# A change to a kernel

A Trainium2 kernel in raw Bass. Each change is traced through the code before it is run; then its result is given, and at the end why.

## The inputs

From the reference program:

~~~python
kernel_name = 'mk_conv_seq_d4_conv_nchw128_a60b3b'
~~~

The reference program's inputs, by name, type and shape:

~~~text
x: float32 [16, 128, 56, 56]
L0_conv_pos_w: float32 [128, 1, 3, 3]
L0_conv_pos_b: float32 [128]
L0_conv_ln1_g: float32 [128]
L0_conv_ln1_b: float32 [128]
L0_conv_qkv_w: float32 [128, 384]
L0_conv_qkv_b: float32 [384]
L0_conv_lepe_w: float32 [128, 1, 5, 5]
L0_conv_lepe_b: float32 [128]
L0_conv_wo_w: float32 [128, 128]
L0_conv_wo_b: float32 [128]
L0_conv_ln2_g: float32 [128]
L0_conv_ln2_b: float32 [128]
L0_conv_mlp_w1: float32 [128, 384]
L0_conv_mlp_b1: float32 [384]
L0_conv_mlp_w2: float32 [384, 128]
L0_conv_mlp_b2: float32 [128]
L1_conv_w_tm: float32 [4, 128, 3, 3]
L1_conv_b_tm: float32 [4]
L1_conv_w_tr: float32 [2, 128, 3, 3]
L1_conv_b_tr: float32 [2]
L1_conv_w_dcn: float32 [128, 128, 3, 3]
L1_conv_gn_gamma: float32 [128]
L1_conv_gn_beta: float32 [128]
L2_conv_w1: float32 [2, 8, 16, 16]
L2_conv_b1: float32 [2, 8, 16]
L2_conv_w2: float32 [2, 8, 16, 16]
L2_conv_b2: float32 [2, 8, 16]
L3_conv_w1: float32 [128, 1, 3, 3]
L3_conv_b1: float32 [128]
L3_conv_p1: float32 [128, 128, 1, 1]
L3_conv_pb1: float32 [128]
L3_conv_w2: float32 [128, 1, 3, 3]
L3_conv_b2: float32 [128]
L3_conv_p2: float32 [128, 128, 1, 1]
L3_conv_pb2: float32 [128]
~~~

## The kernel

This version passes the check below. Parts that the changes do not touch are left out, as marked.

~~~python
from contextlib import ExitStack, contextmanager
import concourse.bass as bass
from concourse import mybir
F32 = mybir.dt.float32
BF16 = mybir.dt.bfloat16
I32 = mybir.dt.int32
I16 = mybir.dt.int16
U32 = mybir.dt.uint32
ALU = mybir.AluOpType
ACT = mybir.ActivationFunctionType
AX = mybir.AxisListType
C = 128
# ... lines 13 to 16 left out
NCK = H // CH_ROWS
# ... lines 18 to 22 left out
def at(i):
    return START + i
# ... lines 25 to 35 left out
GROUPS = 3
# ... lines 37 to 47 left out
def sample_phase(nc, B, x_img, tables, d, out_img, peak_d):
    with ExitStack() as ctx:
# ... lines 50 to 71 left out
        smp = sb("smp", [TP, GROUPS, 3, C])
# ... lines 73 to 101 left out
        S = {n: sem(n) for n in names}
# ... lines 103 to 122 left out
        group = lambda b, t, g: (b * TILES + t) * GROUPS + g
# ... lines 124 to 147 left out
        def ring(q, j, t, g):
            n = (j * TILES + t) * GROUPS + g
            return n % NG, q * (2 * TILES * GROUPS // NG) + n // NG
# ... lines 151 to 205 left out
        def _(pool):
# ... lines 207 to 210 left out
            def period(p, q, j, tiles, table, fold):
                if tiles:
# ... lines 213 to 215 left out
                    for t in range(TILES):
                        rows = slice(0, rows_in(t))
                        for g in range(GROUPS):
# ... lines 219 to 226 left out
        def _(dve):
# ... lines 228 to 272 left out
            def lerp(p, q, j, t, g):
# ... lines 274 to 277 left out
                dve.wait_ge(S["turned"], at(n - GROUPS + 1))
# ... lines 279 to 309 left out
            def norm(f, j, k):
                px = slice(k * PIECE, (k + 1) * PIECE)
                dve.wait_ge(s_xin[k % 2], 32 * f + 16 * (k // 2) + 16)
                dve.sem_inc(S["issue"], 1)
                dve.scalar_tensor_tensor(out=img[:, j, px], in0=img[:, j, px], scalar=stat[:, 7:8], in1=xin[:, k % 2], op0=ALU.mult, op1=ALU.add).then_inc(S["gn"], 1)
# ... lines 315 to 350 left out
            def period(p, q, j, tiles, table, fold):
                f, o = p - 1, 1 - j
                for t in range(TILES):
# ... lines 354 to 378 left out
                    if fold and NORM_SLOT <= t < NORM_SLOT + 2:
                        for k in range(2):
                            norm(f, o, 2 * (t - NORM_SLOT) + k)
# ... lines 382 to 587 left out
                n = KXG[m][1] * H
                act.wait_ge(S["l1"], at(MX * f + m + 1))
                act.wait_ge(S["l2"], at(MX * f + m))
                act.activation(hid[:, 0, 0:n], p_fold[0][:, 0:n], ACT.Relu, bias=V["b1r"])
                act.activation(hid[:, 1, 0:n], p_fold[1][:, 0:n], ACT.Relu, bias=V["b1i"]).then_inc(S["relu1"], 1)
            def mix_value(f, p, m, table):
                n = KXG[m][1] * H
                if table:
                    act.wait_ge(S["offs"], at(p + 2))
                act.wait_ge(S["l2"], at(MX * f + m + 1))
                act.wait_ge(S["im"], at(MX * f + m))
                act.activation(val[:, 0, 0:n], p_prod[0][:, 0:n], ACT.Identity, bias=V["b2r"])
                act.activation(val[:, 1, 0:n], p_prod[1][:, 0:n], ACT.Identity, bias=V["b2i"]).then_inc(S["val"], 1)
            def store(f, j):
                act.wait_ge(S["prodc"], at(GR * (f + 1)))
                act.dma_start(out_img[bass.ds(f, 1)].rearrange("o c n -> (o c) n"), img[:, j, :]).then_inc(S["stored"], 16)
            def period(p, q, j, tiles, table, fold):
                f, o = p - 1, 1 - j
                for t in range(TILES):
                    if tiles:
                        copy_samples(p, j, t, 0)
                    if fold and MIX + 1 <= t < MIX + 1 + MX:
                        mix_value(f, p, t - MIX - 1, table)
                    if tiles:
                        copy_samples(p, j, t, 1)
                        copy_samples(p, j, t, 2)
                    if fold and t == 1:
                        root(f)
                    if table:
                        if t == 0:
                            pad(p + 1)
                        if ROWS_SLOT <= t < ROWS_SLOT + NCK:
                            copy_rows(p + 1, t - ROWS_SLOT)
                        for v in cells_at(t):
                            for u in range(2):
                                copy_cells(p + 1, 2 * v + u)
                    if fold and NORM_SLOT <= t < NORM_SLOT + 2:
                        for k in range(2):
                            positive(f, o, 2 * (t - NORM_SLOT) + k)
                    if fold:
                        for name, g in folds(t):
                            copy_turned(f, name, g)
                    if fold and MIX <= t < MIX + MX:
                        mix_relu(f, t - MIX)
                    if fold and t == END_SLOT:
                        store(f, o)
                    if tiles and t % CHUNK == CHUNK - 1:
                        result(p, j, t // CHUNK, CHUNK * TP, fold)
                    elif tiles and t == TILES - 1:
                        result(p, j, t // CHUNK, LAST, fold)
            pad(0)
            for c in range(NCK):
                copy_rows(0, c)
            for u in range(CELLS):
                copy_cells(0, u)
            over_periods(act, period)
            act.wait_ge(S["peak"], at(B))
            act.wait_ge(S["stored"], 16 * B + START)
            act.dma_start(peak_d, peak[:, 0:1]).then_inc(S["stored"], 16)
            act.wait_ge(S["stored"], 16 * B + 16 + START)
def pixel_bases():
    import numpy as np
    n = np.minimum(np.arange(TILES * TP), HW - 1).reshape(TILES, TP).T
    return np.stack([n // W + 1, n % W + 1], 2).astype(np.float32)
WIN = 8
NWIN = H // WIN
NW = NWIN * NWIN
WPX = WIN * WIN
HEADS = 4
HD = C // HEADS
TOPK = 4
DVE_TAPS = 16
LAST_TAPS = 10
DVE_TAPS3 = 4
# ... lines 662 to 667 stand in the diff
        sb = lambda name, shape, dt=F32: ctx.enter_context(nc.sbuf_tensor("at_" + name, shape, dt))
        ps = lambda name, shape, dt=F32: ctx.enter_context(nc.psum_tensor("at_" + name, shape, dt))
        sem = lambda name: ctx.enter_context(cleared_semaphore(nc, "at_" + name))
        ident = sb("ident", [C, C])
        mean_of = sb("mean_of", [C, C])
        vec = sb("vec", [C, len(VEC0)])
        taps3 = sb("taps3", [C, 9])
        taps5 = sb("taps5", [C, 25])
        diag3 = sb("diag3", [C, 9, C])
        diag5 = sb("diag5", [C, 25, C])
        wqkv = sb("wqkv", [C, 3 * C])
        wo = sb("wo", [C, C])
        w1 = sb("w1", [C, HID * C])
        w2 = sb("w2", [C, HID, C])
        eps = sb("eps", [C, 1])
        flat = sb("flat", [C, HW])
        padded = sb("padded", [C, HP, HP])
        x1 = sb("x1", [C, HW])
        dev = sb("dev", [C, HW])
        y = sb("y", [C, NW, WPX])
        kv = sb("kv", [C, NW, 2, WPX])
        vpad = sb("vpad", [C, H + 4, W + 4])
        oimg = sb("oimg", [C, HW])
        sq = sb("sq", [C, 2, CPX])
        ysum = sb("ysum", [C, NW])
        qm = sb("qm", [C, NW])
        km = sb("km", [C, NW])
        logit = sb("logit", [NW, NW])
        top = sb("top", [NW, 8])
        top_at = sb("top_at", [NW, 8], U32)
        chosen = sb("chosen", [1, NW * TOPK], U32)
        qz = sb("qz", [C, 2, NWIN, HEADS, WPX])
        qb = sb("qb", [C, 1])
        kvsel = sb("kvsel", [C, 2, 2, TOPK, WPX])
        prob = sb("prob", [C, 2, 2, TOPK * WPX])
        probT = sb("probT", [C, 2, 4, C])
        vT = sb("vT", [C, 2, 2, C])
        nmax = sb("nmax", [C, 2, 2])
        tot = sb("tot", [C, 2, 2])
        inv = sb("inv", [C, 2, 2])
        hid = sb("hid", [C, 2, HID, CPX])
        bank = [ps(f"bank{k}", [C, 512]) for k in range(8)]
        names = ("const zero log log2 posed tapped diag load padfree pad conv x1 mean dev sq var std rn y kv kcopy vcopy vpad ysum qkm qkmc logit lcopy "
                 "top topidx issue sel issue_pe q qz s vt vtc nb exp rec pn pt ptc pv oc lepe lepe2 qb wo x2 mean2 dev2 sq2 var2 std2 rn2 z "
                 "m1 gelu m2 fin stored chosen").split()
        S = {n: sem(n) for n in names}
        block = ctx.enter_context(nc.Block())
        def buf(odd, v):
            return (odd + v) % 2
        def each_row(engine, row):
            row(0, 0, True, False)
            with engine.Fori(0, (NWIN - 3) // 2) as j:
                row(2 * j + 1, 1, False, False)
                row(2 * j + 2, 0, False, False)
            row(NWIN - 2, 1, False, False)
            row(NWIN - 1, 0, False, True)
        def share(total, v):
            return total * v // NWIN
        def std1(c):
# ... lines 727 to 733 stand in the diff
            return {0: 0, 1: 1, 2: 0, 3: 0}.get(c, c - 2)
        def ck(c):
            return slice(c * CPX, (c + 1) * CPX)
        V = {n: vec[:, k:k + 1] for k, n in enumerate(VEC0)}
        @block.sync
        def _(sp):
            for dst, src in ((ident, w["ident"]), (mean_of, w["mean_of"]), (vec, w["vec0"]), (taps3, w["taps3"]), (taps5, w["taps5"]),
                             (wqkv, w["wqkv"]), (wo, w["wo"]), (w1, w["w1"]), (w2, w["w2"])):
                sp.dma_start(dst[:], src).then_inc(S["const"], 16)
            def load(b):
                sp.dma_start(flat[:], x_d[bass.ds(b, 1)].rearrange("o c n -> (o c) n")).then_inc(S["load"], 16)
            load(0)
            def serve(b, more):
                if more:
                    sp.wait_ge(S["padfree"], at(b + 1))
                    load(b + 1)
                sp.wait_ge(S["topidx"], at(b + 1))
                sp.dma_start(chosen[:].rearrange("o (w k) -> o w k", k=TOPK), top_at[:, 0:TOPK]).then_inc(S["chosen"], 16)
                sp.wait_ge(S["fin"], at(NCK * (b + 1)))
                sp.dma_start(out_img[bass.ds(b, 1)].rearrange("o c n -> (o c) n"), oimg[:]).then_inc(S["stored"], 16)
            with sp.Fori(0, B - 1) as b:
                serve(b, True)
            serve(B - 1, False)
            sp.wait_ge(S["stored"], 16 * B + START)
        @block.gpsimd
        def _(pool):
            pool.memset(vpad[:], 0.0).then_inc(S["zero"], 1)
            pool.memset(padded[:], 0.0).then_inc(S["zero"], 1)
            pool.memset(qz[:], 0.0).then_inc(S["zero"], 1)
            pool.memset(eps[:], LN_EPS).then_inc(S["zero"], 1)
            pool.sem_inc(S["sel"], START)
            pool.sem_inc(S["stored"], START)
            with pool.Fori(0, B) as b:
                pool.wait_ge(S["chosen"], 16 * b + 16)
                pool.wait_ge(S["vcopy"], at(NCK * (b + 1)))
                pool.sem_inc(S["issue"], 1)
                def row(r, odd, first, last):
                    for v in range(NWIN):
                        n = b * NW + r * NWIN + v
                        pool.wait_ge(S["vt"], at(n - 1))
                        pool.sem_inc(S["issue"], 1)
                        for k in range(TOPK):
                            src = pool.value_load(chosen[0:1, bass.ds(r * (NWIN * TOPK) + (v * TOPK + k), 1)], min_val=0, max_val=NW - 1)
                            copy = pool.tensor_copy(kvsel[:, buf(odd, v), :, k, :], kv[:, bass.ds(src, 1), :, :].rearrange("c o t p -> c (o t) p"))
                        copy.then_inc(S["sel"], 1)
                each_row(pool, row)
        @block.tensor
        def _(pe):
            for n in ("conv mean var kv qkm logit q s vt pt pv lepe lepe2 wo mean2 var2 m1 m2".split()):
                pe.sem_inc(S[n], START)
            pe.wait_ge(S["diag"], 34)
            pe.wait_ge(S["const"], 144)
            def conv(b, c):
                if c >= 2:
                    pe.wait_ge(S["x1"], at(NCK * b + c - 1))
                for k in range(DVE_TAPS3, 9):
                    last = pe.matmul(bank[c % 2][:, 0:CPX], diag3[:, k, :],
                                     padded[:, WIN * c + k // 3:WIN * c + k // 3 + WIN, k % 3:k % 3 + W], start=(k == DVE_TAPS3), stop=(k == 8))
                last.then_inc(S["conv"], 1)
            def mean(b, c):
                pe.wait_ge(S["x1"], at(NCK * b + c + 1))
                if c >= 2:
                    pe.wait_ge(S["dev"], at(NCK * b + c - 1))
                pe.matmul(bank[2 + c % 2][:, 0:CPX], mean_of[:], x1[:, ck(c)], start=True, stop=True).then_inc(S["mean"], 1)
            def var(b, c):
                pe.wait_ge(S["sq"], at(NCK * b + c + 1))
                if c >= 2:
                    pe.wait_ge(S["log"], at(NCK * b + c - 1))
                pe.matmul(bank[4 + c % 2][:, 0:CPX], mean_of[:], sq[:, c % 2, :], start=True, stop=True).then_inc(S["var"], 1)
            def keys_values(b, c):
                pe.wait_ge(S["y"], at(NCK * b + c + 1))
                if kv_before(c):
                    pe.wait_ge(S["vcopy"], at(NCK * b + kv_before(c)))
                    pe.wait_ge(S["vpad"], at(NCK * b + kv_before(c)))
# ... lines 808 to 810 left out
                last.then_inc(S["kv"], 1)
            def choose(b):
                pe.wait_ge(S["ysum"], at(NCK * (b + 1)))
                pe.wait_ge(S["vpad"], at(NCK * (b + 1)))
                for t in range(2):
                    last = pe.matmul(bank[t][:, 0:NW], wqkv[:, t * C:(t + 1) * C], ysum[:], start=True, stop=True)
                last.then_inc(S["qkm"], 1)
                pe.wait_ge(S["qkmc"], at(2 * b + 2))
                pe.matmul(bank[2][0:NW, 0:NW], qm[:], km[:], start=True, stop=True).then_inc(S["logit"], 1)
            def queries(b, r):
                pe.wait_ge(S["qz"], at(2 * (NCK * b + r)))
                pe.matmul(bank[0][:, 0:CPX], wqkv[:, 0:C], y[:, bass.ds(r * NWIN, NWIN), :], start=True, stop=True).then_inc(S["q"], 1)
            def scores(n, i, odd, v):
                pe.wait_ge(S["sel"], at(n + 1))
                pe.wait_ge(S["exp"], at(n - 1))
                for g in range(2):
                    last = pe.matmul(bank[1 + i][:, g * 256:(g + 1) * 256], qz[:, odd, v, 2 * g:2 * g + 2, :].rearrange("c h p -> c (h p)"),
                                     kvsel[:, i, 0, :, :].rearrange("c k p -> c (k p)"), start=True, stop=True)
                last.then_inc(S["s"], 1)
            def turn_values(n, i):
                pe.wait_ge(S["vtc"], at(n))
                for g in range(2):
                    last = pe.transpose(bank[3][:, g * C:(g + 1) * C],
                                        kvsel[:, i, 1, 2 * g:2 * g + 2, :].rearrange("c k p -> c (k p)"), ident[:])
                last.then_inc(S["vt"], 1)
            def turn_probs(n, i):
                pe.wait_ge(S["pn"], at(n + 1))
                pe.wait_ge(S["ptc"], at(n - 1))
                for kh in range(2):
                    for g in range(2):
                        last = pe.transpose(bank[4 + i][:, (2 * kh + g) * C:(2 * kh + g + 1) * C],
                                            prob[:, i, g, kh * C:(kh + 1) * C], ident[:])
                last.then_inc(S["pt"], 1)
            def weigh_values(n, i):
                pe.wait_ge(S["ptc"], at(n + 1))
                pe.wait_ge(S["vtc"], at(n + 1))
                pe.wait_ge(S["oc"], at(n))
                pe.sem_inc(S["issue_pe"], 1)
                for h in range(HEADS):
                    p = slice(HD * h, HD * (h + 1))
                    for kh in range(2):
                        last = pe.matmul(bank[6][p, 0:WPX], vT[:, i, kh, p], probT[:, i, 2 * kh + h // 2, h % 2 * WPX:(h % 2 + 1) * WPX],
                                         start=(kh == 0), stop=(kh == 1))
                last.then_inc(S["pv"], 1)
            def lepe(b, r, taps, first=False):
                for k in taps:
                    if k == DVE_TAPS and not first:
                        pe.wait_ge(S["tapped"], at(DVE_TAPS * (NCK * b + r - 1) + 1))
                    mm = pe.matmul(bank[7][:, 0:CPX], diag5[:, k, :], vpad[:, bass.ds(r * WIN + k // 5, WIN), k % 5:k % 5 + W],
                                   start=(k == DVE_TAPS), stop=(k == 24))
                    if k == 24:
                        mm.then_inc(S["lepe"], 1)
            def lepe_last(b, taps):
                for k in taps:
                    if k == LAST_TAPS:
                        pe.wait_ge(S["tapped"], at(DVE_TAPS * (NCK * (b + 1) - 1) + 1))
                    mm = pe.matmul(bank[7][:, 0:CPX], diag5[:, k, :], vpad[:, (NCK - 1) * WIN + k // 5:NCK * WIN + k // 5, k % 5:k % 5 + W],
                                   start=(k == LAST_TAPS), stop=(k == DVE_TAPS - 1))
                    if k == DVE_TAPS - 1:
                        mm.then_inc(S["lepe2"], 1)
            def out_proj(b, c):
                if c >= 2:
                    pe.wait_ge(S["x2"], at(NCK * b + c - 1))
                pe.matmul(bank[c % 2][:, 0:CPX], wo[:], oimg[:, ck(c)], start=True, stop=True).then_inc(S["wo"], 1)
            def mean2(b, c):
                pe.wait_ge(S["x2"], at(NCK * b + c + 1))
                if c >= 1:
                    pe.wait_ge(S["dev2"], at(NCK * b + c))
                pe.matmul(bank[2][:, 0:CPX], mean_of[:], dev[:, ck(c)], start=True, stop=True).then_inc(S["mean2"], 1)
            def var2(b, c):
                pe.wait_ge(S["sq2"], at(NCK * b + c + 1))
                if c >= 2:
                    pe.wait_ge(S["log2"], at(NCK * b + c - 1))
                pe.matmul(bank[3 + c % 2][:, 0:CPX], mean_of[:], sq[:, c % 2, :], start=True, stop=True).then_inc(S["var2"], 1)
# ... lines 885 to 891 stand in the diff
                last.then_inc(S["m1"], 1)
            def mlp_out(b, c):
                pe.wait_ge(S["gelu"], at(NCK * b + c + 1))
                if c >= 2:
                    pe.wait_ge(S["fin"], at(NCK * b + c - 1))
                for j in range(HID):
                    last = pe.matmul(bank[7 if c % 2 else 3][:, 0:CPX], w2[:, j, :], hid[:, c % 2, j, :], start=(j == 0), stop=(j == HID - 1))
                last.then_inc(S["m2"], 1)
            with pe.Fori(0, B) as b:
                pe.wait_ge(S["pad"], b + 1)
                for c in range(NCK + 2):
                    if c < NCK:
                        conv(b, c)
                    if c == 1:
                        pe.wait_ge(S["fin"], at(NCK * b))
                    if 1 <= c <= NCK:
                        mean(b, c - 1)
                    if c >= 2:
                        var(b, c - 2)
                    if c >= NCK - 1:
                        keys_values(b, c - (NCK - 1))
                for c in range(3, NCK):
                    keys_values(b, c)
                choose(b)
                pe.wait_ge(S["vcopy"], at(NCK * (b + 1)))
                pe.wait_ge(S["vpad"], at(NCK * (b + 1)))
                pe.sem_inc(S["issue"], 1)
                queries(b, 0)
                lepe(b, 0, range(DVE_TAPS, 25), first=True)
                pe.wait_ge(S["qz"], at(2 * NCK * b + 2))
                def row(r, odd, first, last):
                    for v in range(NWIN):
                        n = b * NW + r * NWIN + v
                        if v == 0 and not first:
                            pe.wait_ge(S["qz"], at(2 * (NCK * b + r + 1)))
                        scores(n, buf(odd, v), odd, v)
                        if not first or v >= 2:
                            weigh_values(n - 2, buf(odd, v))
                        turn_values(n, buf(odd, v))
                        if not first or v >= 1:
                            turn_probs(n - 1, buf(odd, v + 1))
                        if last and 1 <= v < NWIN - 1:
                            more = DVE_TAPS - LAST_TAPS
                            lepe_last(b, range(LAST_TAPS + more * (v - 1) // (NWIN - 2), LAST_TAPS + more * v // (NWIN - 2)))
                        if not last:
                            if v >= 1:
                                pe_taps = 25 - DVE_TAPS
                                lepe(b, r + 1, range(DVE_TAPS + pe_taps * (v - 1) // (NWIN - 1), DVE_TAPS + pe_taps * v // (NWIN - 1)))
                            if v == 3:
                                queries(b, r + 1)
                each_row(pe, row)
                n = NW * b + NW
                weigh_values(n - 2, 1)
                turn_probs(n - 1, 0)
                weigh_values(n - 1, 0)
                pe.wait_ge(S["oc"], at(NW * (b + 1)))
                for c in range(NCK + 2):
                    if c < NCK:
                        out_proj(b, c)
                    if 1 <= c <= NCK:
                        mean2(b, c - 1)
                    if c >= 2:
                        var2(b, c - 2)
                for c in range(NCK + 1):
                    if c < NCK:
                        mlp_in(b, c)
                    if c >= 1:
                        mlp_out(b, c - 1)
        @block.vector
        def _(dve):
            for n in ("posed tapped x1 dev rn y vpad ysum qkmc lcopy top topidx nb rec pn oc x2 dev2 rn2 z fin".split()):
                dve.sem_inc(S[n], START)
            dve.wait_ge(S["const"], 144)
            for k in range(9):
# ... lines 966 to 986 left out
            def norm(b, c):
                i = NCK * b + c + 1
                dve.wait_ge(S["std"], at(i))
                dve.tensor_tensor(dev[:, ck(c)], dev[:, ck(c)], std1(c), ALU.mult).then_inc(S["rn"], 1)
                dve.wait_ge(S["rn"], at(i))
                dve.tensor_scalar(y[:, NWIN * c:NWIN * (c + 1), :].rearrange("c v (r q) -> c v r q", q=WIN),
                                  dev[:, ck(c)].rearrange("c (r v q) -> c v r q", r=WIN, v=NWIN),
                                  V["ln1_g"], V["ln1_b"], ALU.mult, ALU.add).then_inc(S["y"], 1)
                dve.wait_ge(S["y"], at(i))
                dve.tensor_reduce(ysum[:, NWIN * c:NWIN * (c + 1)], y[:, NWIN * c:NWIN * (c + 1), :], AX.X, ALU.add).then_inc(S["ysum"], 1)
            def image_values(b, c):
                dve.wait_ge(S["vcopy"], at(NCK * b + c + 1))
                dve.tensor_scalar(vpad[:, WIN * c + 2:WIN * (c + 1) + 2, 2:W + 2].rearrange("c r (v q) -> c v r q", q=WIN),
                                  kv_bank(c, 1)[:, 0:CPX].rearrange("c (v r q) -> c v r q", r=WIN, q=WIN), V["v_b"], None, ALU.add).then_inc(S["vpad"], 1)
            def choose(b):
                dve.wait_ge(S["qkm"], at(b + 1))
                dve.tensor_scalar(qm[:], bank[0][:, 0:NW], 1.0 / WPX, V["q_b"], ALU.mult, ALU.add).then_inc(S["qkmc"], 1)
                dve.tensor_scalar(km[:], bank[1][:, 0:NW], 1.0 / WPX, V["k_b"], ALU.mult, ALU.add).then_inc(S["qkmc"], 1)
                dve.wait_ge(S["logit"], at(b + 1))
                dve.tensor_scalar(logit[:], bank[2][0:NW, 0:NW], QSCALE, None, ALU.mult).then_inc(S["lcopy"], 1)
                dve.wait_ge(S["lcopy"], at(b + 1))
                dve.sem_inc(S["issue"], 1)
                dve.max(top[:], logit[:]).then_inc(S["top"], 1)
                dve.wait_ge(S["top"], at(b + 1))
                dve.sem_inc(S["issue"], 1)
                dve.max_index(top_at[:], top[:], logit[:]).then_inc(S["topidx"], 1)
            def score_max(n, i):
                dve.wait_ge(S["s"], at(n + 1))
                dve.wait_ge(S["exp"], at(n - 1))
                dve.tensor_reduce(nmax[:, i, :], bank[1 + i][:].rearrange("c (g k) -> c g k", g=2), AX.X, ALU.max,
                                  negate=True).then_inc(S["nb"], 1)
            def normalise(n, i):
                dve.wait_ge(S["exp"], at(n + 1))
                dve.reciprocal(inv[:, i, :], tot[:, i, :]).then_inc(S["rec"], 1)
                dve.wait_ge(S["rec"], at(n + 1))
                for g in range(2):
                    last = dve.tensor_scalar(prob[:, i, g, :], prob[:, i, g, :], inv[:, i, g:g + 1], None, ALU.mult)
                last.then_inc(S["pn"], 1)
            def sums(r):
                return oimg[:, bass.ds(r * CPX, CPX)].rearrange("c (r w) -> c r w", w=W)
            def outputs(n, r, v, tapped):
                dve.wait_ge(S["pv"], at(n + 1))
                dve.wait_ge(S["tapped"], at(tapped))
                here = sums(r)[:, :, WIN * v:WIN * (v + 1)]
                dve.scalar_tensor_tensor(out=here, in0=bank[6][:, 0:WPX].rearrange("c (r q) -> c r q", q=WIN), scalar=V["lepe_b"],
                                         in1=here, op0=ALU.add, op1=ALU.add).then_inc(S["oc"], 1)
            def tap(b, r, k, v):
                if k == 0:
                    dve.wait_ge(S["lepe"], at(NCK * b + r + 1))
                else:
                    dve.wait_ge(S["tapped"], at(DVE_TAPS * (NCK * b + r) + k))
                    if v >= 2:
                        dve.wait_ge(S["oc"], at(NW * b + NWIN * r + v - 1))
                start = bank[7][:, 0:CPX].rearrange("c (r w) -> c r w", w=W) if k == 0 else sums(r)
                dve.scalar_tensor_tensor(out=sums(r), in0=vpad[:, bass.ds(r * WIN + k // 5, WIN), k % 5:k % 5 + W],
                                         scalar=taps5[:, k:k + 1], in1=start, op0=ALU.mult, op1=ALU.add).then_inc(S["tapped"], 1)
            def rest_of_taps(b, r):
                dve.wait_ge(S["lepe2"], at(b + 1))
                dve.wait_ge(S["tapped"], at(DVE_TAPS * (NCK * b + r) + LAST_TAPS))
                dve.wait_ge(S["oc"], at(NW * b + NWIN * r + NWIN - 2))
                dve.tensor_tensor(sums(r), sums(r), bank[7][:, 0:CPX].rearrange("c (r w) -> c r w", w=W), ALU.add)\
                   .then_inc(S["tapped"], DVE_TAPS - LAST_TAPS)
            def residual2(b, c):
                dve.wait_ge(S["wo"], at(NCK * b + c + 1))
                dve.scalar_tensor_tensor(out=dev[:, ck(c)], in0=bank[c % 2][:, 0:CPX], scalar=V["wo_b"], in1=x1[:, ck(c)],
                                         op0=ALU.add, op1=ALU.add).then_inc(S["x2"], 1)
            def deviation2(b, c):
                dve.wait_ge(S["mean2"], at(NCK * b + c + 1))
                dve.tensor_tensor(z[:, ck(c)], dev[:, ck(c)], bank[2][:, 0:CPX], ALU.subtract).then_inc(S["dev2"], 1)
            def norm2(b, c):
                i = NCK * b + c + 1
                dve.wait_ge(S["std2"], at(i))
                dve.tensor_tensor(z[:, ck(c)], z[:, ck(c)], std2(c), ALU.mult).then_inc(S["rn2"], 1)
                dve.wait_ge(S["rn2"], at(i))
                dve.tensor_scalar(z[:, ck(c)], z[:, ck(c)], V["ln2_g"], V["ln2_b"], ALU.mult, ALU.add).then_inc(S["z"], 1)
            def finish(b, c):
                dve.wait_ge(S["m2"], at(NCK * b + c + 1))
                dve.scalar_tensor_tensor(out=oimg[:, ck(c)], in0=bank[7 if c % 2 else 3][:, 0:CPX], scalar=V["mlp_b2"], in1=dev[:, ck(c)],
                                         op0=ALU.add, op1=ALU.add).then_inc(S["fin"], 1)
# ... lines 1066 to 1079 stand in the diff
                image_values(b, 1)
                for c in range(4, NCK):
                    norm(b, c)
                    image_values(b, c - 2)
                image_values(b, NCK - 2)
                image_values(b, NCK - 1)
                choose(b)
                dve.wait_ge(S["stored"], 16 * b + START)
                dve.sem_inc(S["issue"], 1)
                def row(r, odd, first, last):
                    for v in range(NWIN):
                        n = b * NW + r * NWIN + v
                        score_max(n, buf(odd, v))
                        taps = LAST_TAPS if last else DVE_TAPS
                        done, end = share(taps, v), share(taps, v + 1)
                        if v >= 2:
                            outputs(n - 2, r, v - 2, DVE_TAPS * (NCK * b + r) + done)
                        elif not first:
                            outputs(n - 2, r - 1, v - 2 + NWIN, DVE_TAPS * (NCK * b + r))
                        tap(b, r, done, v)
                        normalise(n, buf(odd, v))
                        for k in range(done + 1, end):
                            tap(b, r, k, v)
                    if last:
                        rest_of_taps(b, r)
                each_row(dve, row)
                for v in (NWIN - 2, NWIN - 1):
                    outputs(NW * b + NW - NWIN + v, NWIN - 1, v, DVE_TAPS * NCK * (b + 1))
                for c in range(NCK + 1):
                    if c < NCK:
# ... lines 1110 to 1116 stand in the diff
        @block.scalar
        def _(act):
            for n in ("sq std log log2 kcopy vcopy qz vtc exp ptc sq2 std2 gelu padfree".split()):
                act.sem_inc(S[n], START)
            act.wait_ge(S["zero"], 4)
            act.wait_ge(S["qb"], 1)
            act.wait_ge(S["const"], 144)
            z = y[:].rearrange("c w p -> c (w p)")
            def square(b, c):
                act.wait_ge(S["dev"], at(NCK * b + c + 1))
                if c >= 2:
                    act.wait_ge(S["var"], at(NCK * b + c - 1))
                act.activation(sq[:, c % 2, :], dev[:, ck(c)], ACT.Square).then_inc(S["sq"], 1)
            def log_var(b, c):
                act.wait_ge(S["var"], at(NCK * b + c + 1))
                act.activation(std1(c), bank[4 + c % 2][:, 0:CPX], ACT.Ln, bias=eps[:]).then_inc(S["log"], 1)
            def deviate(b, c):
                act.wait_ge(S["log"], at(NCK * b + c + 1))
                act.activation(std1(c), std1(c), ACT.Exp, scale=-0.5).then_inc(S["std"], 1)
            def copy_kv(b, c):
                act.wait_ge(S["kv"], at(NCK * b + c + 1))
                for t, s, bias in ((0, "kcopy", "k_b"), (1, "vcopy", "v_b")):
                    act.activation(kv[:, NWIN * c:NWIN * (c + 1), t, :], kv_bank(c, t)[:, 0:CPX].rearrange("c (v p) -> c v p", p=WPX),
                                   ACT.Identity, bias=V[bias]).then_inc(S[s], 1)
            def queries(b, r, heads, odd, first=False):
                act.wait_ge(S["q"], at(NCK * b + r + 1))
                act.wait_ge(S["s"], at(NW * b) if first else at(NW * b + NWIN * (r - 1)))
                for h in heads:
                    p = slice(HD * h, HD * (h + 1))
                    last = act.activation(qz[p, odd, :, h, :], bank[0][p, 0:CPX].rearrange("c (v p) -> c v p", p=WPX),
                                          ACT.Identity, bias=qb[p, :], scale=QSCALE)
                last.then_inc(S["qz"], 1)
            def exponent(n, i):
                act.wait_ge(S["nb"], at(n + 1))
                act.wait_ge(S["pt"], at(n - 1))
                for g in range(2):
                    last = act.activation(prob[:, i, g, :], bank[1 + i][:, g * 256:(g + 1) * 256], ACT.Exp,
                                          bias=nmax[:, i, g:g + 1], accum_out=tot[:, i, g:g + 1])
                last.then_inc(S["exp"], 1)
            def turned_values(n, i):
                act.wait_ge(S["vt"], at(n + 1))
                act.wait_ge(S["pv"], at(n - 1))
                act.activation(vT[:, i].rearrange("c g p -> c (g p)"), bank[3][:, 0:2 * C], ACT.Copy).then_inc(S["vtc"], 1)
            def copy_probs(n, i):
                act.wait_ge(S["pt"], at(n + 1))
                act.wait_ge(S["pv"], at(n - 1))
                act.activation(probT[:, i].rearrange("c g p -> c (g p)"), bank[4 + i][:], ACT.Copy).then_inc(S["ptc"], 1)
            def square2(b, c):
                act.wait_ge(S["dev2"], at(NCK * b + c + 1))
                if c >= 2:
                    act.wait_ge(S["var2"], at(NCK * b + c - 1))
                act.activation(sq[:, c % 2, :], z[:, ck(c)], ACT.Square).then_inc(S["sq2"], 1)
            def log_var2(b, c):
                act.wait_ge(S["var2"], at(NCK * b + c + 1))
                act.activation(std2(c), bank[3 + c % 2][:, 0:CPX], ACT.Ln, bias=eps[:]).then_inc(S["log2"], 1)
            def deviate2(b, c):
                act.wait_ge(S["log2"], at(NCK * b + c + 1))
                act.activation(std2(c), std2(c), ACT.Exp, scale=-0.5).then_inc(S["std2"], 1)
            def gelu(b, c):
                act.wait_ge(S["m1"], at(NCK * b + c + 1))
                if c >= 2:
                    act.wait_ge(S["m2"], at(NCK * b + c - 1))
                for j in range(HID):
                    last = act.activation(hid[:, c % 2, j, :], bank[4 + j][:, 0:CPX], ACT.Gelu, bias=V[f"mlp_b1_{j}"])
                last.then_inc(S["gelu"], 1)
            def pad(b):
                act.wait_ge(S["load"], 16 * b + 16)
                act.activation(padded[:, 1:H + 1, 1:W + 1], flat[:].rearrange("c (h w) -> c h w", w=W), ACT.Copy).then_inc(S["pad"], 1)
# ... lines 1185 to 1202 stand in the diff
                queries(b, 0, range(2, 4), 0, first=True)
                def row(r, odd, first, last):
                    for v in range(NWIN):
                        n = b * NW + r * NWIN + v
                        if not first or v >= 1:
                            copy_probs(n - 1, buf(odd, v + 1))
                        exponent(n, buf(odd, v))
                        turned_values(n, buf(odd, v))
                        if not last and v in (4, 5):
                            queries(b, r + 1, range(2 * v - 8, 2 * v - 6), 1 - odd)
                each_row(act, row)
                copy_probs(NW * b + NW - 1, 0)
                if more:
                    act.wait_ge(S["x1"], at(NCK * (b + 1)))
                    pad(b + 1)
                for c in range(1, NCK + 2):
                    if c <= NCK:
# ... lines 1220 to 1227 stand in the diff
            with act.Fori(0, B - 1) as b:
                image(b, True)
            image(B - 1, False)
VEC0 = ["pos_b", "ln1_g", "ln1_b", "q_b", "k_b", "v_b", "lepe_b", "wo_b", "ln2_g", "ln2_b", "mlp_b2", "mlp_b1_0", "mlp_b1_1", "mlp_b1_2"]
VEC2 = ["gamma", "beta", "b1r", "b1i", "b2r", "b2i"]
def transform_matrices():
    import numpy as np
    n = np.arange(W)
    root = np.sqrt(float(W))
    fw = np.zeros((2, W, KX, 2, 2))
    ang = 2 * np.pi * np.outer(n, np.arange(KX)) / W
    for r in range(2):
        fw[r, :, :, r, 0] = np.cos(ang) / root
        fw[r, :, :, r, 1] = -np.sin(ang) / root
    ang = 2 * np.pi * np.outer(n, n) / H
    co, si = np.cos(ang) / root, np.sin(ang) / root
    fh = np.zeros((H, 2, 2, H))
    fh[:, 0, 0], fh[:, 0, 1], fh[:, 1, 0], fh[:, 1, 1] = co, -si, si, co
    ih = np.zeros((2, H, H, 2))
    ih[0, :, :, 0], ih[0, :, :, 1], ih[1, :, :, 0], ih[1, :, :, 1] = co, si, -si, co
    iw = np.zeros((2, KX, 2, 2, W))
    ang = 2 * np.pi * np.outer(np.arange(KX), n) / W
    weight = np.full((KX, 1), 2.0)
    weight[0] = weight[-1] = 1.0
    sine = np.sin(ang)
    sine[0] = sine[-1] = 0.0
    for r in range(2):
        iw[r, :, 0, r] = weight * np.cos(ang) / root
        iw[r, :, 1, r] = -weight * sine / root
    f = lambda a, r, c: np.ascontiguousarray(a.reshape(r, c).astype(np.float32))
    return {"dft_fw": f(fw, 2 * W, 4 * KX), "dft_fh": f(fh, 2 * H, 2 * H), "dft_ih": f(ih, 2 * H, 2 * H), "dft_iw": f(iw, 4 * KX, 2 * W)}
Q8, Q4 = 127.0, 7.0
VEC3 = ["b1", "pb1", "b2", "pb2"]
def quantised_phase(nc, B, x_img, peak_d, w, out_img):
    with ExitStack() as ctx:
        sb = lambda name, shape, dt=F32: ctx.enter_context(nc.sbuf_tensor("qu_" + name, shape, dt))
        ps = lambda name, shape, dt=F32: ctx.enter_context(nc.psum_tensor("qu_" + name, shape, dt))
        ident = sb("ident", [C, C])
        vec = sb("vec", [C, len(VEC3)])
        V = {n: vec[:, k:k + 1] for k, n in enumerate(VEC3)}
        raw = {"w1": sb("raw_w1", [C, 9]), "p1": sb("raw_p1", [C, C]), "w2": sb("raw_w2", [C, 9]), "p2": sb("raw_p2", [C, C])}
        whole = {n: sb("whole_" + n, list(a.shape)) for n, a in raw.items()}
        point = {n: sb("point_" + n, [C, C], BF16) for n in ("p1", "p2")}
        diag = {n: sb("diag_" + n, [C, 9, C], BF16) for n in ("w1", "w2")}
        peaks = sb("peaks", [C, 5])
        tops = sb("tops", [C, 5])
        scale = sb("scale", [C, 5])
        inv = sb("inv", [C, 5])
        hi = sb("hi", [C, 2])
        lo = sb("lo", [C, 2])
        few = sb("few", [C, 16])
        held = sb("held", [C, B * HW], I16)
        held_q = held[:].bitcast(BF16)
        xin = sb("xin", [C, 2, HW])
        real = sb("real", [C, 2, HW])
        padded = sb("padded", [C, 2, HP, HP], BF16)
        quant = sb("quant", [C, 2, HW], BF16)
        relued = sb("relued", [C, 4, CPX])
        chunk_hi = sb("chunk_hi", [C, NCK])
        bank = [ps(f"bank{k}", [C, 512]) for k in range(8)]
        ck = lambda c: slice(c * CPX, (c + 1) * CPX)
        back4 = lambda c: {0: 3, 1: 3, 2: 3, 3: NCK}.get(c, 4)
        img = lambda b: bass.ds(b * HW, HW)
        rows = lambda a: a.rearrange("c (h w) -> c h w", w=W)
        def one_ahead(eng, start, finish):
            start(0, 0)
            if B > 2:
                with eng.Fori(0, B // 2 - 1) as pair:
                    start(pair, 1)
                    finish(pair, 0)
                    start(pair + 1, 0)
                    finish(pair, 1)
            start(B // 2 - 1, 1)
            finish(B // 2 - 1, 0)
# ... lines 1302 to 1638 left out
~~~

## The check

Each version is built for the chip and then run in the instruction-level simulator with its race detector on. The run must end, and the outputs must be finite and agree with the reference within bounds. A version can fail by a data race, a semaphore race, a deadlock, NaN or inf, wrong values, a read of memory that it has not written, or a refusal by the build. The simulator fills memory that was never written with NaN and refuses most reads of bytes that still belong to an earlier tile.

## Change 1, to the kernel above

~~~diff
--- before.py
+++ after.py
@@ -662,6 +662,7 @@
 HID = 3
 LN_EPS = 1e-6
 QSCALE = float(C) ** -0.5
+LOG_AND_EXP = "natural_log_exp_and_others"
 def attention_phase(nc, B, x_d, w, out_img):
     with ExitStack() as ctx:
         ctx.callback(nc.all_engine_barrier)
@@ -727,7 +728,6 @@
             return kv[:].rearrange("c w t p -> c (w t p)")[:, 2 * CPX * c:2 * CPX * c + CPX]
         def std2(c):
             return x1[:, ck(c)]
-        GROUPS = ((0, 4), (4, NCK))
         def kv_bank(c, t):
             return bank[(6, 6, 0, 2)[c if c < 4 else 1 + (c - 4) % 3] + t]
         def kv_before(c):
@@ -885,7 +885,9 @@
             z = y[:].rearrange("c w p -> c (w p)")
             def mlp_in(b, c):
                 pe.wait_ge(S["z"], at(NCK * b + c + 1))
-                if c >= 1:
+                if c == 0:
+                    pe.wait_ge(S["log2"], at(NCK * (b + 1)))
+                else:
                     pe.wait_ge(S["gelu"], at(NCK * b + c))
                 for j in range(HID):
                     last = pe.matmul(bank[4 + j][:, 0:CPX], w1[:, j * C:(j + 1) * C], z[:, ck(c)], start=True, stop=True)
@@ -1066,14 +1068,12 @@
             with dve.Fori(0, B) as b:
                 dve.wait_ge(S["pad"], b + 1)
                 for c in range(NCK + 1):
-                    if c == NCK - 1:
-                        norm(b, 0)
-                    if c == NCK:
-                        norm(b, 1)
                     if c < NCK:
                         residual(b, c)
                     if c >= 1:
                         deviation(b, c - 1)
+                    if c >= NCK - 1:
+                        norm(b, c - NCK + 1)
                 image_values(b, 0)
                 norm(b, 2)
                 norm(b, 3)
@@ -1110,7 +1110,9 @@
                         residual2(b, c)
                     if c >= 1:
                         deviation2(b, c - 1)
-                for c in range(NCK):
+                    if c >= 4:
+                        norm2(b, c - 4)
+                for c in range(NCK - 3, NCK):
                     norm2(b, c)
                 for c in range(NCK):
                     finish(b, c)
@@ -1185,18 +1187,17 @@
                 act.wait_ge(S["pad"], b + 1)
                 act.sem_inc(S["padfree"], 1)
             def image(b, more):
+                act.preload_act_table_set(LOG_AND_EXP)
                 for c in range(1, NCK + 2):
                     if c <= NCK:
                         square(b, c - 1)
                     if c >= 2:
                         log_var(b, c - 2)
-                    if c - 1 == GROUPS[0][1]:
-                        for k in range(*GROUPS[0]):
-                            deviate(b, k)
+                    if c >= 3:
+                        deviate(b, c - 3)
                     if c >= NCK:
                         copy_kv(b, c - NCK)
-                for k in range(*GROUPS[1]):
-                    deviate(b, k)
+                deviate(b, NCK - 1)
                 for c in range(2, NCK):
                     copy_kv(b, c)
                 queries(b, 0, range(0, 2), 0, first=True)
@@ -1220,8 +1221,9 @@
                         square2(b, c - 1)
                     if c >= 2:
                         log_var2(b, c - 2)
-                for c in range(NCK):
-                    deviate2(b, c)
+                    if c >= 3:
+                        deviate2(b, c - 3)
+                deviate2(b, NCK - 1)
                 for c in range(NCK):
                     gelu(b, c)
             pad(0)
~~~

### Trace

1. Hunks in order.
 - Module constant `LOG_AND_EXP` is added.
 - The local `GROUPS = ((0, 4), (4, NCK))` is removed; the module's `GROUPS = 3` stays.
 - PE `mlp_in`: c == 0 gains a wait on `log2`; the target is banks 4 + j.
 - DVE first half: `norm(b, 0)` and `norm(b, 1)` move behind `residual` and `deviation` in trips NCK-1 and NCK (`dev`, `y`, `ysum`, std1).
 - DVE second half: `norm2` enters the residual2 loop at c >= 4, and the rest follows from NCK-3 (`z`, std2 in `x1`).
 - ACT first half: `preload_act_table_set` is added; `deviate` moves into the loop (std1, inside `kv`).
 - ACT second half: `deviate2` moves into the loop.

2. Sizes. The line for H is left out. `each_row` covers row 0, pairs over `(NWIN - 3) // 2`, then NWIN-2 and NWIN-1, so NWIN is odd. `ck(c)` beside `NWIN * c` makes one chunk one row of windows, so NCK = NWIN. Seven is used below as a trial size; the loop bounds are also checked symbolically.

3. Does a use of the removed tuple survive? Its printed uses, `range(*GROUPS[0])`, `GROUPS[0][1]` and `range(*GROUPS[1])`, are all in the ACT hunk and are deleted. The left-out lines of this phase are PE 808 to 810 and DVE 966 to 986, which show nothing either way.

4. Coverage of the moved calls. `deviate(b, c - 3)` for c = 3..8 gives 0..5, then `deviate(b, NCK - 1)` gives 6. `deviate2` is the same. Early norm: c = 6, 7 gives 0, 1, followed by 2, 3 and 4..6. `norm2(b, c - 4)` for c = 4..7 gives 0..3, then `range(4, 7)`; in general NCK-4 is followed by NCK-3. Each counter (`std`, `rn`, `y`, `std2`, `rn2`, `z`) still advances once per chunk in ascending order, from one engine each. No semaphore acquires a second incrementer.

5. Does early `deviate` read an unfinished logarithm? It waits `S["log"]` at NCK*b + c + 1. At ACT c = 3, `log_var(b, 1)` has been issued and `deviate(b, 0)` waits for one log this image, chunk 0's own. At c = 8, `deviate(b, 5)` waits for six. The final one waits for seven. Each in-place exponent has its input completed.

6. std1 lives in `kv`. Could `copy_kv` overwrite it too soon? Chunk c of `kv` spans elements 2*CPX*c to 2*CPX*(c+1); std1(c) is its first CPX. `copy_kv(0)` at ACT c = 7 waits `kv`, PE waits `y` for chunk 0, and DVE's `y` instruction follows a wait on `rn`, after std1(0) was read. Other chunks' std1 lie outside. `log_var` keeps its place against the previous image's reads of `kv`, and `deviate` touches only what that log wrote.

7. Does norm's in-place write of `dev` meet `square`? `norm(c)` waits `std`, reached through `log`, `var` and `sq` of that chunk, so ACT's read is complete. The DVE write by `deviation(c)` is in the same chain, since `square` waits on `dev`.

8. Can the new DVE order close a cycle in the first half?
 - DVE c = 6: `residual(6)` needs conv 6; `deviation(5)` needs mean 5. PE issues both at c = 6 ahead of `keys_values(0)`, and var 4 there needs only square 4.
 - `norm(0)` needs std 0, from ACT c = 3. So y 0 arrives and PE passes to c = 7.
 - PE c = 7: mean 6 needs x1 seven and dev 4. var 5 needs square 5, ACT c = 6, which needs dev 5, already done. `keys_values(1)` needs y 1.
 - DVE c = 7: `deviation(6)` takes mean 6, then `norm(1)` needs std 1, from ACT c = 4.
 - `keys_values(1)` shares banks 6 and 7 with chunk 0. The body of `kv_before` is not printed; a wait for one `vcopy` and one `vpad` is the demanding case. ACT c = 7 is square 6, log 5 (var 5 precedes `keys_values(1)` on PE), deviate 4, `copy_kv(0)`. DVE then reaches `image_values(b, 0)`. No loop back to PE.
 - ACT c = 8: log 6 needs var 6 at PE c = 8, which needs square 6. `copy_kv(1)` then needs `keys_values(1)`. Both arrive, and deviate 6 follows, so norm 6 is served.

9. PSUM in that region. `keys_values(2)` uses banks 0 and 1, formerly conv. It waits y 2, produced after `residual(6)`, and mean 6 on PE already waited for all seven x1. `keys_values(3)` uses banks 2 and 3; y 3 follows std 3, and `norm(3)` remains behind `deviation(6)`. The DVE queue is in order, though the Trainium skill warns that data visibility needs more; bank 3 was last read by deviation 5 (mean 5), bank 2 by deviation 6, whose completion is carried to PE by square 6, `sq`, and var 6's wait before PE leaves c = 8. That is semaphore ordering, not mere issue order.

10. Can second-half `norm2` deadlock? DVE c = 4: deviation2 3 uses mean2 3, from PE c = 4, which needs x2 four and dev2 three, both available. `norm2(0)` needs std2 0: ACT c = 3 runs square2 2 (dev2 2 at DVE c = 3), log 1 (var2 1 at PE c = 3), deviate2 0. None needs DVE beyond c = 4. At DVE c = 7, `norm2(3)` needs ACT c = 6: square2 5 uses dev2 5 from DVE c = 6, and log 4 uses var2 4 from PE c = 6. It closes for the middle trips likewise.

11. Does early `norm2` disturb a reader? Its write to z chunk c follows square2 c through std2. std2(c) replaces x1 chunk c, read earlier by residual2 c; x2, mean2, dev2, sq2, var2 order that read ahead of `log_var2`.

12. Early z removes an implicit order: `mlp_in(0)` previously followed every log because all deviate2 came later. var2 uses banks 3 and 4, and mlp_in writes 4, 5, 6. Could z 0 release bank 4 while ACT reads log 5? The added `pe.wait_ge(S["log2"], at(NCK * (b + 1)))` requires all logs. It covers bank 3 for `mlp_out(0)` as well, since log 6 reads bank 3. `log2` is seeded with START by ACT, matching `at`. ACT reaches log 6 without any mlp result, so this wait is satisfiable.

13. The preload. The Trainium skill's ScalarE page names `natural_log_exp_and_others` as holding both exp and ln, and says cheap functions fill every set and that the compiler places a load before an activation that needs one. Gelu later needs its own set. The new instruction names no tensor or semaphore; the builder's definition of it is not printed, so nothing printed shows a refusal.

14. Weighing. The riskiest new access is PE's bank 4 write in `mlp_in(0)`, closed by the `log2` wait for all NCK chunks. Both pipelines advance, counts remain aligned and shared storage stays ordered. The forecast is a pass, with residual doubt about the preload call.

Verdict before the run: it passes the check (chance of passing: 88 in 100).

### Result

The version passed the check. It also gave the right result on a Trainium2 chip.

## Why change 1 passed

A near version failed with a data race:

~~~text
PsumBankConflict: PSUM bank conflict (core 0): PE WRITE(at_bank4) and the earlier Activation READ(at_bank4) both use PSUM bank 4, partitions 0-31, and nothing orders them: the earlier instruction is Activation instruction #278 and engine PE is only synchronized with Activation instructions through #277.
Prior Instruction I-6692 : ACT Activation wait:S[at_var2]>=R[Activation_tmp_6077] out=[dt.float32@at_x1_set+2240:[[3136, 128], [1, 448]]] in=[dt.float32@at_bank4_set:[[512, 128], [1, 448]], dt.float32@at_eps_set:[[1, 128], [1, 1]], 1, 0] func=ActivationFunctionType.Ln  update:S[at_log2]++1
[cut]
~~~

From that version to this one:

~~~diff
--- before.py
+++ after.py
@@ -886,5 +886,7 @@
             def mlp_in(b, c):
                 pe.wait_ge(S["z"], at(NCK * b + c + 1))
-                if c >= 1:
+                if c == 0:
+                    pe.wait_ge(S["log2"], at(NCK * (b + 1)))
+                else:
                     pe.wait_ge(S["gelu"], at(NCK * b + c))
                 for j in range(HID):
~~~

The riskiest access is the first MLP matmul of `mlp_in(b, 0)`, which writes bank 4 (`bank[4 + j]`). `log_var2` reads `bank[3 + c % 2]`, so odd chunks also use bank 4. Before change 1 the wait on `z` covered this, because every `deviate2` followed all the logs and `norm2` followed them. With `deviate2` and `norm2` moved into the loops, chunk 0's `z` needs only an early log, so it says nothing of the later ones.

The near version lacks the `log2` wait. Its message names an Activation `Ln` writing `at_x1_set+2240`; 2240 = 5 × 448, so it is `log_var2` of chunk 5, reading bank 4. PE's last earlier wait on ACT is `var2(b, 6)`: `sq2` for seven squares and `log2` for five logs. At ACT c = 7, `square2` of chunk 6 is issued just before that log. This fits PE being synchronized through #277 while the log is #278; that #277 is that square, and that the unnamed PE write is `mlp_in(b, 0)`, are likely.

`pe.wait_ge(S["log2"], at(NCK * (b + 1)))` waits for all seven logs and closes the gap. The rule is in the message: a PE write and an ACT read of one PSUM bank in the same 32-partition quadrant must be ordered. The Trainium skill's PSUM page says such a collision is a hardware error that the chip does not arbitrate.

The trace in hindsight. Step 12 decided it: it found that early `z` drops the implied order with the logs, and named log 5 and bank 4, the read in the near version's message.

Step 8 is false where it says "The body of `kv_before` is not printed". It is printed: `return {0: 0, 1: 1, 2: 0, 3: 0}.get(c, c - 2)`, giving 1 for chunk 1, the case the step assumed. Step 8 is also false where it says that var 4 "needs only square 4": `var` at c >= 2 also waits on `log`, here for three logs; ACT issues the third ahead of square 4, so the conclusion stands.

Steps 7 and 8 rest on the left-out bodies of `residual` and `deviation`. Step 2's trial of seven is borne out by the message: 3136 / 448 = 7. The pass settles the preload doubt of step 13 and the first-half deadlock question of step 8 for this program.

To carry over. When normalisation chunks are pipelined so that the first result is released before the last chunk's logarithm, check whether the next stage's first matmul reuses a PSUM bank that a later logarithm still reads, and which wait now covers that read.
